# A change to a kernel

A Trainium2 kernel in raw Bass. Each change is traced through the code before it is run; then its result is given, and at the end why.

## The inputs

The reference program's inputs, by name, type and shape:

~~~text
x: float32 [8, 256, 512]
ctx_2048: float32 [8, 256, 512]
g_xattn: float32 [1]
g_ffn: float32 [1]
L0_xattn_time_decay: float32 [512]
L0_xattn_time_first: float32 [512]
L0_ffn_Wg: float32 [512, 4]
L0_ffn_bg: float32 [4]
L0_ffn_W1: float32 [4, 512, 2048]
L0_ffn_W2: float32 [4, 2048, 512]
~~~

## The kernel

This version passes the check below. Parts that the changes do not touch are left out, as marked.

~~~python
from contextlib import ExitStack
import math
import numpy as np
import concourse.bass as bass
from concourse import mybir
P = 128
BATCH, SEQ, D = 8, 256, 512
N = BATCH * SEQ
E, H, TOPK = 4, 2048, 2
CAP = N // E
TT = N // P
CT = D // P
HT = H // P
ST = CAP // P
SPT = SEQ // P
GROUPS = (1, 2, 2, 2, 1)
NG = len(GROUPS)
FIRST = tuple(SPT * sum(GROUPS[:g]) for g in range(NG + 1))
UNITS = NG * CT
UN = 2 * SEQ
RING = 8
SHIFT = 7.5
DIGIT = 3
LANES = 1 << DIGIT
ROUNDS = 10
Q = P // (E * LANES)
HB = 4
WARM = 12
FAR = 10000.0
EPS = 1e-5
START = 4
U_LEAST = -62.0
H_LESS = 512.0
ALU = mybir.AluOpType
ACT = mybir.ActivationFunctionType
AX = mybir.AxisListType
# ... lines 37 to 41 left out
RMAX = bass.bass_isa.ReduceOp.max
C_ID, C_TRI, C_GRP, C_IOTA, C_TOK, C_RESET, C_ONE, C_LANE = 0, 128, 256, 384, 512, 528, 656, 664
C_ALL = C_LANE + ROUNDS
S_TD, S_GATE, S_WG, S_BG = 0, 2 * CT, 2 * CT + 2, 2 * CT + 2 + CT * E
S_ALL = S_BG + E
def shift(r):
    return DIGIT * (ROUNDS - 1 - r)
def tiles_of(g):
    return range(FIRST[g], FIRST[g + 1])
def runs(a, b):
    cuts = [a] + [t for t in range(a + 1, b) if t % RING == 0] + [b]
    return list(zip(cuts[:-1], cuts[1:]))
def group_of(tile):
    return max(g for g in range(NG) if FIRST[g] <= tile)
STATS = {0: (2, 3), 1: (4, 5), 2: (6, 7), 3: (8, 9), 4: (10, 11), 5: (12, 13), 8: (14,), 9: (15,)}
EDGE1 = (0, 2, 4, 6, 10, 14, 16)
SCALES1 = {0: 1, 1: 2, 3: 3, 5: 4, 9: 5}
ROWS_IN = {0: (2, 3), 1: (4, 5), 3: (6,), 4: (7,), 5: (8, 9), 6: (10,), 7: (11,), 8: (12,), 9: (13,),
# ... lines 60 to 62 left out
SUMS = (10, 11, 14, 15)
EDGE2 = (0, 2, 6, 10, 13, 16)
COPY_AT = CT * (NG - 1)
def rows_out(step):
    g = step // CT - 1
    if g < 0:
        return []
    k = step % CT
    tiles = tiles_of(g)
    return [tiles[k]] if k < len(tiles) else []
def constant_table():
    t = np.zeros((P, C_ALL), np.float32)
    t[:, C_ID:C_ID + P] = np.eye(P)
    t[:, C_TRI:C_TRI + P] = np.triu(np.ones((P, P)), 1)
    t[:, C_GRP:C_GRP + P] = np.kron(np.ones((Q, Q)), np.kron(np.eye(E), np.ones((LANES, LANES))))
    t[:, C_ONE:C_ONE + LANES] = np.tile(np.eye(LANES), (P // LANES, 1))
    t[:, C_IOTA:C_IOTA + P] = np.arange(P)
    t[:, C_TOK:C_TOK + TT] = np.arange(TT)[None] * P + np.arange(P)[:, None]
    t[:, C_RESET:C_RESET + 2 * E * TT] = (np.arange(2 * E * TT) % TT != 0)
    lane = np.arange(P, dtype=np.int32)[:, None] % LANES
    t[:, C_LANE:] = np.concatenate([lane << shift(r) for r in range(ROUNDS)], 1).astype(np.int32).view(np.float32)
    return t
def program(nc, x, ctx_in, w1, w2, scalars, consts, out):
    xn2_table = nc.dram_tensor("xn2_table", (N, D), F32, kind="Internal").ap()
# ... lines 87 to 94 left out
    with stack:
        def sb(name, shape, dt=F32):
            return stack.enter_context(nc.sbuf_tensor(name, shape, dt))
        def sem(name):
            return stack.enter_context(nc.semaphore(name))
# ... lines 100 to 104 left out
        ident = cst[:, C_ID:C_ID + P]
# ... lines 106 to 119 left out
        def part(home, at, dims, dt=F32):
            cols = math.prod(dims)
            words = cols * (2 if dt in (F16, BF16) else 4) // 4
            v = home[:, at[0]:at[0] + words]
            at[0] += words
            v = v if dt == F32 else v.bitcast(dt)
            if len(dims) == 2:
                return v.rearrange("p (a b) -> p a b", a=dims[0])
            if len(dims) == 3:
                return v.rearrange("p (a b c) -> p a b c", a=dims[0], b=dims[1])
            return v
# ... lines 131 to 137 left out
        w1_hi = part(early, at, (CT, H), F16)
        w1_lo = part(early, at, (CT, H), F16)
# ... lines 140 to 165 left out
        tok = part(arena, at, (ST, D))
        tok_hi = part(arena, at, (CT, CAP), F16)
        tok_lo = part(arena, at, (CT, CAP), F16)
# ... lines 169 to 172 left out
        hot = part(arena, at, (TT, P), F16)
# ... lines 174 to 203 left out
        flags = sb("flags", [P, 2, E, TT], BF16)
# ... lines 205 to 209 left out
        put = sb("put", [P, E, TT, ST * 4], F16)
# ... lines 211 to 224 left out
        ps = stack.enter_context(nc.psum_tensor("ps", [P, 8, 512], F32))
        PX, PL = 4, 7
        PR = [5, 6] * (TT // 2 - 1) + [3, 0]
        PC, PW, PF, PG, PI = 7, 4, 5, 6, 4
        PT_L = 1
        PH, PY, PT, PT0 = [0, 1, 6, 7], [2, 3], [4, 5], [2, 3, 4, 5]
# ... lines 231 to 302 left out
        b_taken = sem("list_taken")
        c_tok = [sem(f"tokens_landed_{k}") for k in range(ST)]
        c_tokt = sem("tokens_transposed")
        c_tokhi = sem("token_hi_ready")
        c_toklo = sem("token_lo_ready")
        c_wtop = sem("weight_top_ready")
        c_w1sum = sem("w1_magnitudes_summed")
        c_hsc = sem("h_scale_steps")
        c_wall = sem("weight_top_shared")
        c_topt = sem("weight_top_transposed")
        c_first = sem("all_reduce_loaded")
        c_w2sum = sem("w2_magnitudes_summed")
        c_wpow = sem("weight_power_ready")
        c_wpow2 = sem("weight_power_bounded")
        c_wpow3 = sem("weight_power_inverted")
        c_down = sem("weight_scale_ready")
        c_w1hi = sem("w1_hi_ready")
        c_w1lo = sem("w1_lo_ready")
        c_w2hi = sem("w2_hi_ready")
        c_w2lo = sem("w2_lo_ready")
        c_h = sem("h_in_psum")
        c_gelu = sem("gelu_ready")
        c_hhi = sem("h_hi_ready")
        c_hlo = sem("h_lo_ready")
        c_y = sem("y_in_psum")
        c_yscs = sem("yscale_steps")
        c_yout = sem("y_rows_ready")
        c_add = [sem("rows_added_0"), sem("rows_added_1")]
        def start(eng, *sems):
            for x in sems:
                eng.sem_inc(x, START)
        passed = {name: sem(f"passed_{name}") for name in ("pe", "act", "pool", "dve")}
        def hold(eng, name):
            eng.sem_inc(passed[name], 1)
        def pair(u, first, last):
            both = ps[:, 2 * (u % 2):2 * (u % 2) + 2, :].rearrange("p b s -> p (b s)")
            return both[:, first:last]
        def piece_of(t):
            return t if t < SPT else t // 2 + 1 if t < FIRST[2] else FIRST[2] // 2 + group_of(t) - 1
        def length(u):
            return GROUPS[u // CT] * SEQ
        def starts(ap, u):
            return ap.rearrange("p (b s) -> p b s", s=SEQ)[:, :, 0:1]
        block = stack.enter_context(nc.Block())
        @block.sync
        def _(sp):
            def rows_of(v, first, last):
                return v[:, first:last, :]
            for t in range(SPT):
                sp.dma_start(x_sb[:, t:t + 1, :], rows_of(x_v, t, t + 1)).then_inc(s_x[piece_of(t)], 16)
            sp.dma_start(cst[:, 0:C_TRI], consts[:, 0:C_TRI]).then_inc(s_id, 16)
            sp.wait_ge(s_x[piece_of(SPT - 1)], 16)
            for t in range(FIRST[1], FIRST[2], 2):
                sp.dma_start(x_sb[:, t:t + 2, :], rows_of(x_v, t, t + 2)).then_inc(s_x[piece_of(t)], 16)
            a, b = FIRST[1], FIRST[2]
            sp.dma_start(c_sb[:, a:b, :], rows_of(c_v, a, b)).then_inc(s_c[1], 16)
            sp.dma_start(cst[:, C_TRI:], consts[:, C_TRI:]).then_inc(s_cst, 16)
            a, b = FIRST[2], FIRST[3]
            sp.dma_start(x_sb[:, a:b, :], rows_of(x_v, a, b)).then_inc(s_x[piece_of(a)], 16)
            sp.dma_start(c_sb[:, a:RING, :], rows_of(c_v, a, RING)).then_inc(s_c[2], 16)
            for g in range(3, NG):
                a, b = FIRST[g], FIRST[g + 1]
                sp.dma_start(x_sb[:, a:b, :], rows_of(x_v, a, b)).then_inc(s_x[piece_of(a)], 16)
            start(sp, s_w1, s_w2)
            sp.wait_ge(s_m, FIRST[3] - RING)
            sp.dma_start(c_sb[:, 0:FIRST[3] - RING, :], rows_of(c_v, RING, FIRST[3])).then_inc(s_c[3], 16)
            sp.wait_ge(s_m, FIRST[4] - RING)
# ... lines 370 to 373 left out
            def store_x1(g):
                a, b = FIRST[g], FIRST[g + 1]
                sp.wait_ge(s_x1, b)
                sp.dma_start(out_v[:, a:b, :], x_sb[:, a:b, :]).then_inc(s_x1st[g], 16)
            def store_xn2(g):
                a, b = FIRST[g], FIRST[g + 1]
                sp.wait_ge(s_xn2, b)
                for i, j in runs(a, b):
                    sp.dma_start(xn2_v[:, i:j, :], xn2[:, i % RING:i % RING + j - i, :]).then_inc(s_xn2st[g], 16)
            def first_w2(k, groups):
                for g in groups:
                    sp.wait_ge(s_x1st[g], 16)
                a, b = k * HT // CT, (k + 1) * HT // CT
                sp.dma_start(w2_raw[:, a:b, :], w2_v[:, 0, a:b, :]).then_inc(s_w2q[k], 16)
            for g in range(NG - 2):
# ... lines 389 to 397 left out
            first_w2(3, (4,))
            with sp.Fori(1, E) as e:
                sp.wait_ge(c_w1hi, START + e * CT)
                sp.wait_ge(c_w1lo, START + e * CT)
                sp.dma_start(w1_raw[:, :, :], w1_v[:, bass.ds(e, 1)].rearrange("p a k h -> p (a k) h")).then_inc(s_w1, 16)
                sp.wait_ge(c_w2hi, START + e * HT)
                sp.wait_ge(c_w2lo, START + e * HT)
                sp.dma_start(w2_raw[:, :, :], w2_v[:, bass.ds(e, 1)].rearrange("p a t d -> p (a t) d")).then_inc(s_w2, 16)
        @block.tensor
        def _(pe):
            start(pe, b_prefix, c_tokt, c_h, c_y)
            def kv(u):
                g, ct = u // CT, u % CT
                if u >= 2:
                    pe.wait_ge(s_den if GROUPS[g] > 1 else s_num, u - 1)
                for i, t in enumerate(tiles_of(g)):
                    if ct == 0:
# ... lines 415 to 418 left out
                for i, t in enumerate(tiles_of(g)):
                    if ct == 0:
                        pe.wait_ge(s_m, t + 1)
                    last = nc.tensor.transpose(pair(u, i * P, (i + 1) * P), mv[:, t % RING, ct * P:(ct + 1) * P], ident)
                last.then_inc(s_kv, 1)
            def xt(u):
                g, ct = u // CT, u % CT
                if u >= 1:
                    pe.wait_ge(s_x1t, u)
                for i, t in enumerate(tiles_of(g)):
                    last = nc.tensor.transpose(ps[:, PX, i * P:(i + 1) * P], x_sb[:, t, ct * P:(ct + 1) * P], ident)
                last.then_inc(s_xt, 1)
            def residual_rows(t):
                g = group_of(t)
                part_t = slice((t - FIRST[g]) * P, (t - FIRST[g] + 1) * P)
                pe.wait_ge(s_x1t, CT * (g + 1))
                if 2 <= t < FIRST[NG - 1]:
                    pe.wait_ge(s_x1, t - 1)
                for k in range(CT):
                    last = nc.tensor.transpose(ps[:, PR[t], k * P:(k + 1) * P], x1t[:, g % 2, k, part_t], ident)
                last.then_inc(s_row, 1)
            def router(u):
                g, ct, q = u // CT, u % CT, u // CT % (NG - 1)
                cols = slice(0, length(u)) if g < NG - 1 else slice(UN - length(u), UN)
                pe.wait_ge(s_x1t, u + 1)
                if u == 0:
                    pe.wait_ge(setup_d, 6)
                if u == COPY_AT:
                    pe.wait_ge(s_ltc, 1)
                nc.tensor.matmul(ps[32 * q:32 * q + E, PL, cols], wg_c[:, ct, :], x1t[:, g % 2, ct, 0:length(u)],
                                 start=ct == 0, stop=ct == CT - 1).then_inc(s_lgu, 1)
            def router_rows(part):
                pe.wait_ge(s_ltc, part + 1)
                for b in (2 * part, 2 * part + 1):
                    last = nc.tensor.transpose(ps[:, PT_L, b * P:(b + 1) * P], lgt[:, b * P:(b + 1) * P], ident)
                last.then_inc(s_ltt, 1)
            pe.wait_ge(s_id, 16)
            kv(0)
# ... lines 457 to 459 left out
            for k in range(CT):
                last = nc.tensor.matmul(ps[:, PL, 0:E], ones32[:, :], wg_raw[:, k, :], start=k == 0, stop=k == CT - 1)
            last.then_inc(setup_p, 1)
            for u in range(UNITS):
                if u + 2 < UNITS:
# ... lines 465 to 475 left out
            router_rows(1)
            def top_everywhere(count, m, bank):
                pe.wait_ge(c_wtop, START + count)
                nc.tensor.transpose(ps[:, bank, 0:P], wtop[:, m:m + 1].to_broadcast([P, P]), ident).then_inc(c_topt, 1)
            for i in range(TT // Q):
                if i % (TT // Q // 2) == 0:
                    pe.wait_ge(b_wide, i // (TT // Q // 2) + 1)
                last = nc.tensor.transpose(ps[:, 0, i * P:(i + 1) * P], prob_x[:, i, :], ident)
            last.then_inc(b_lanes, 1)
            for r in range(ROUNDS):
                pe.wait_ge(b_spot, r + 1)
                nc.tensor.matmul(ps[:, PC, 0:LANES], group16[:, :], spot[:, :], start=True, stop=True).then_inc(b_lane_n, 1)
                if r == 0:
                    top_everywhere(1, 0, PW)
            pe.wait_ge(b_thr, 1)
            nc.tensor.transpose(ps[:, PW, 0:P], base[:, 0:1].bitcast(F32).to_broadcast([P, P]), ident).then_inc(b_thrall, 1)
            pe.wait_ge(b_flags, START + 2)
            f = flags[:, :, :, :].rearrange("p a e t -> p (a e t)")
            nc.tensor.matmul(ps[:, PF, 0:2 * E * TT], tri16[:, :], f, start=True, stop=True).then_inc(b_prefix, 1)
            nc.tensor.matmul(ps[:, PG, 0:2 * E * TT], ones16[:, :], f, start=True, stop=True).then_inc(b_prefix, 1)
            for t in range(TT):
                if t % (TT // 2) == 0:
                    pe.wait_ge(b_hot, t // (TT // 2) + 1)
                last = nc.tensor.matmul(ps[:, PI, 0:ST * 4], hot[:, t, :], put[:, 0, t, :], start=t == 0, stop=t == TT - 1)
            last.then_inc(b_hotused, 1)
            def next_list(e):
                for t in range(TT):
                    if t % (TT // 2) == 0:
                        pe.wait_ge(b_hot, e * 2 + t // (TT // 2) + 3)
                    last = nc.tensor.matmul(ps[:, PI, 0:ST * 4], hot[:, t, :],
                                            put[:, bass.ds(e + 1, 1), t, :].rearrange("p a c -> p (a c)"),
                                            start=t == 0, stop=t == TT - 1)
                last.then_inc(b_hotused, 1)
            def tokens(done, blocks):
                for s in range(ST):
                    pe.wait_ge(c_tok[s], (done + 1) * 16)
                pe.wait_ge(b_taken, done * 2 + 2)
                for k in blocks:
                    if k >= 2:
                        pe.wait_ge(c_tokhi, START + done * CT + k - 1)
                        pe.wait_ge(c_toklo, START + done * CT + k - 1)
                    for s in range(ST):
                        last = nc.tensor.transpose(ps[:, PT[k % 2], s * P:(s + 1) * P], tok[:, s, k * P:(k + 1) * P], ident)
                    last.then_inc(c_tokt, 1)
            def keep_warm(count):
                for k in range(count):
                    nc.tensor.matmul(ps[:, PH[0], :], w1_hi[:, 0, 0:P], w1_hi[:, 0, 0:CAP], start=True, stop=True)
            def first_tokens():
                pe.wait_ge(c_w1hi, START + CT)
                keep_warm(WARM)
                pe.wait_ge(b_taken, 2)
                for s in range(ST):
                    if s > 0:
                        keep_warm(2)
                    pe.wait_ge(c_tok[s], 16)
                    for k in range(CT):
                        last = nc.tensor.transpose(ps[:, PT0[k], s * P:(s + 1) * P], tok[:, s, k * P:(k + 1) * P], ident)
                        if s == ST - 1:
                            last.then_inc(c_tokt, 1)
            def up_product(e):
                pe.wait_ge(c_w1hi, START + (e + 1) * CT)
                hold(pe, "pe")
                with pe.Fori(0, HT // HB) as g:
                    pe.wait_ge(c_w1lo, START + e * CT + g + 1)
                    for q in range(HB):
                        pe.wait_ge(c_gelu, START + e * HT + g * HB + q - HB + 1)
                        at = bass.ds((g * HB + q) * P, P)
                        n = 0
                        for k in range(CT):
                            if q == 0:
                                pe.wait_ge(c_tokhi, START + e * CT + k + 1)
                                pe.wait_ge(c_toklo, START + e * CT + k + 1)
                            for w, t in ((w1_hi, tok_hi), (w1_hi, tok_lo), (w1_lo, tok_hi)):
                                last = nc.tensor.matmul(ps[:, PH[q], :], w[:, k, at], t[:, k, :],
                                                        start=n == 0, stop=n == 3 * CT - 1)
                                n += 1
                        last.then_inc(c_h, 1)
            def down_block(e, s):
                pe.wait_ge(c_yout, START + e * ST + max(s - 1, 0))
                for t in range(HT):
                    if s == 0:
                        pe.wait_ge(c_hhi, START + e * HT + t + 1)
                        pe.wait_ge(c_hlo, START + e * HT + t + 1)
                        pe.wait_ge(c_w2hi, START + e * HT + t + 1)
                        pe.wait_ge(c_w2lo, START + e * HT + t + 1)
                    for n, (h, w) in enumerate(((h_hi, w2_hi), (h_hi, w2_lo), (h_lo, w2_hi))):
                        last = nc.tensor.matmul(ps[:, PY[s % 2], :], h[:, t, s * P:(s + 1) * P], w[:, t, :],
                                                start=t == 0 and n == 0, stop=t == HT - 1 and n == 2)
                last.then_inc(c_y, 1)
            top_everywhere(2, 1, PC)
            first_tokens()
            with pe.Fori(0, E - 1) as e:
                up_product(e)
                next_list(e)
                down_block(e, 0)
                down_block(e, 1)
                tokens(e + 1, (0, 1))
                down_block(e, 2)
                tokens(e + 1, (2, 3))
                down_block(e, 3)
            up_product(E - 1)
            for s in range(ST):
                down_block(E - 1, s)
        @block.scalar
        def _(act):
            act.dma_start(small[:, :], scalars).then_inc(s_small, 16)
            for t in range(SPT):
                act.dma_start(c_sb[:, t:t + 1, :], c_v[:, t:t + 1, :]).then_inc(s_c0[t], 16)
            nc.scalar.preload_act_table(ACT.Tanh)
            act.wait_ge(s_small, 16)
            nc.scalar.activation(tgate[:, :], gates, ACT.Tanh).then_inc(setup_a, 1)
            nc.scalar.preload_act_table_set("natural_log_exp_and_others")
            def first_scale(t):
                act.wait_ge(s_mv1, t + 1)
                nc.scalar.activation(var1[:, t:t + 1], mv1[:, t, 1:2], ACT.Ln, bias=eps[:, :]).then_inc(s_lnv, 1)
                act.wait_ge(s_lnv, t + 1)
                nc.scalar.activation(r1[:, t:t + 1], var1[:, t:t + 1], ACT.Exp, scale=-0.5).then_inc(s_r0, 1)
            def set_decay(k, part):
                act.wait_ge(s_zero, k + 1)
                v = decay[:, k, part * UN:(part + 1) * UN].rearrange("p (b s) -> p b s", s=SEQ)[:, :, 1:SEQ]
                nc.scalar.activation(v, v, ACT.Identity, bias=chan[:, 1, k:k + 1]).then_inc(s_decay, 1)
            def exp_rows(t):
                if t < SPT:
                    act.wait_ge(s_nb0, t + 1)
                    act.wait_ge(s_r0, t + 1)
                else:
                    act.wait_ge(s_nb, 2 * max(g for g in range(len(EDGE1)) if EDGE1[g] <= t))
                if t >= RING:
                    act.wait_ge(s_kv, CT * (group_of(t - RING) + 1))
                nc.scalar.activation(ek[:, t % RING, :], x_sb[:, t, :], ACT.Exp,
                                     bias=nb1[:, t:t + 1], scale=r1[:, t:t + 1]).then_inc(s_ek, 1)
# ... lines 607 to 618 left out
            for k in range(CT):
                set_decay(k, 0)
            start(act, c_tokhi, c_w1hi, c_w2hi, c_gelu, c_w2sum, c_w1sum)
            def take_rows(t):
                act.wait_ge(s_row, t + 1)
                if t >= FIRST[NG - 1]:
                    act.wait_ge(s_bn2, t - EDGE2[NG - 1] + 1)
                nc.scalar.activation(x_sb[:, t, :], ps[:, PR[t], :], ACT.Copy, accum_out=sum2[:, t:t + 1]).then_inc(s_x1, 1)
            def sum_squares(t):
                act.wait_ge(s_x1, t + 1)
                nc.scalar.activation(neg2[:, t:t + 1], sum2[:, t:t + 1], ACT.Copy, scale=-1.0 / D).then_inc(s_neg2, 1)
                act.wait_ge(s_neg2, t + 1)
                nc.scalar.activation(square[:, :], x_sb[:, t, :], ACT.Square, bias=neg2[:, t:t + 1],
                                     accum_out=sq2[:, t:t + 1]).then_inc(s_sq2, 1)
            def one_over_den(u):
                cols = slice(0, length(u))
                act.wait_ge(s_den, u + 1)
                if u >= 2:
                    act.wait_ge(s_y, u - 1)
                nc.scalar.activation(rden[:, u % 2, cols], den[:, u % 2, cols], ACT.Ln,
                                     scale=chan[:, 5, u % CT:u % CT + 1]).then_inc(s_ln, 1)
                act.wait_ge(s_ln, u + 1)
                nc.scalar.activation(rden[:, u % 2, cols], rden[:, u % 2, cols], ACT.Exp, scale=-1.0).then_inc(s_r, 1)
            def router_copy(part):
                act.wait_ge(s_lgu, COPY_AT if part == 0 else UNITS)
                some = slice(part * UN // 2, (part + 1) * UN // 2)
                nc.scalar.copy(lgt[:, some], ps[:, PL, some]).then_inc(s_ltc, 1)
            def w1_half_row(j):
                act.wait_ge(s_w1, START + 16)
                if j >= 2:
                    act.wait_ge(c_w1sum, START + j - 1)
                nc.scalar.activation(burnt[:, j % 2, :], w1_raw[:, j // 2, j % 2 * (H // 2):(j % 2 + 1) * (H // 2)], ACT.Abs,
                                     scale=1.0 / H, accum_out=wmax[:, 0, j:j + 1]).then_inc(c_w1sum, 1)
# ... lines 652 to 675 left out
            def w1_high(e):
                act.wait_ge(c_down, START + 2 * e + 1)
                for k in range(CT):
                    nc.scalar.activation(w1_hi[:, k, :], w1_raw[:, k, :], ACT.Copy, scale=down[:, 0:1]).then_inc(c_w1hi, 1)
            def w1_magnitudes(e):
                act.wait_ge(s_w1, START + (e + 1) * 16)
                act.wait_ge(c_hlo, START + e * HT)
                for k in range(CT):
                    act.wait_ge(c_w1sum, START + 2 * CT + (e - 1) * CT + max(k - 1, 0))
                    nc.scalar.activation(spent[:, k % 2, :], w1_raw[:, k, :], ACT.Abs, scale=1.0 / H,
                                         accum_out=wmax[:, 0, k:k + 1]).then_inc(c_w1sum, 1)
            def w2_magnitudes(e, parts=range(CT)):
                act.wait_ge(c_hlo, START + e * HT)
                if not isinstance(e, int) or e > 0:
                    act.wait_ge(s_w2, START + e * 16)
                for k in parts:
                    if isinstance(e, int) and e == 0:
                        act.wait_ge(s_w2q[k], 16)
                    some = w2_raw[:, k * HT // CT:(k + 1) * HT // CT, :].rearrange("p a b -> p (a b)")
                    act.wait_ge(c_w2sum, START + e * CT + max(k - 1, 0))
                    nc.scalar.activation(spent[:, k % 2, :], some, ACT.Abs, scale=1.0 / (HT * D // CT),
                                         accum_out=wmax[:, 1, k:k + 1]).then_inc(c_w2sum, 1)
            def token_high(done, blocks, bank=PT * 2):
                for k in blocks:
                    act.wait_ge(c_tokt, START + done * CT + k + 1)
                    nc.scalar.copy(tok_hi[:, k, :], ps[:, bank[k], :]).then_inc(c_tokhi, 1)
            def gelu_and_w2(e):
                act.wait_ge(c_down, START + 2 * e + 2)
                act.wait_ge(c_y, START + e * ST)
                hold(act, "act")
                with act.Fori(0, HT // HB) as g:
                    for q in range(HB):
                        at = g * HB + q
                        nc.scalar.activation(w2_hi[:, bass.ds(at, 1), :].rearrange("p a d -> p (a d)"),
                                             w2_raw[:, bass.ds(at, 1), :].rearrange("p a d -> p (a d)"),
                                             ACT.Copy, scale=down[:, 1:2]).then_inc(c_w2hi, 1)
                        act.wait_ge(c_h, START + e * HT + at + 1)
                        act.wait_ge(c_hlo, START + e * HT + g * HB + q - HB + 1)
                        nc.scalar.activation(h_f[:, q, :], ps[:, PH[q], :], ACT.Gelu,
                                             scale=up[:, 0:1]).then_inc(c_gelu, 1)
            nc.scalar.preload_act_table(ACT.Gelu)
            act.wait_ge(s_kv, UNITS)
            act.wait_ge(s_m, TT)
            w2_magnitudes(0, (0, 1))
            w1_high(0)
            w2_magnitudes(0, (2, 3))
            token_high(0, range(CT), PT0)
            with act.Fori(0, E - 1) as e:
                gelu_and_w2(e)
                act.wait_ge(c_h, START + (e + 1) * HT)
                w1_magnitudes(e + 1)
                w1_high(e + 1)
                token_high(e + 1, (0, 1))
                w2_magnitudes(e + 1)
                token_high(e + 1, (2, 3))
            gelu_and_w2(E - 1)
        @block.gpsimd
        def _(pool):
            start(pool, c_wall)
            nc.gpsimd.memset(mhalf[:, :], -0.5).then_inc(s_mhalf, 1)
            pool.wait_ge(s_mhalf, 1)
            nc.gpsimd.tensor_scalar(var2[:, :], mhalf[:, :], 1.0, None, ALU.add).then_inc(s_mhalf, 1)
            pool.wait_ge(s_mhalf, 2)
            def scales1(g):
                some = slice(EDGE1[g], EDGE1[g + 1])
                pool.wait_ge(s_mv1, EDGE1[g + 1])
                hold(pool, "pool")
                nc.gpsimd.tensor_scalar(var1[:, some], mv1[:, some, 1], EPS, None, ALU.add).then_inc(s_var1, 1)
                pool.wait_ge(s_var1, g)
                nc.gpsimd.tensor_tensor(r1[:, some], var1[:, some], mhalf[:, some], ALU.pow).then_inc(s_r1, 1)
                pool.wait_ge(s_r1, g)
                nc.gpsimd.tensor_tensor(nb1[:, some], mv1[:, some, 0], r1[:, some], ALU.mult).then_inc(s_nb, 1)
                pool.wait_ge(s_nb, 2 * g - 1)
                nc.gpsimd.tensor_scalar(nb1[:, some], nb1[:, some], -1.0, -SHIFT, ALU.mult, ALU.add).then_inc(s_nb, 1)
            def m_rows(t):
                if t < FIRST[2]:
                    pool.wait_ge(s_c[1], 16)
                elif t < RING:
                    pool.wait_ge(s_c[2], 16)
                else:
                    pool.wait_ge(s_c[group_of(t) + 1 if t >= FIRST[3] else 3], 16)
                pool.wait_ge(s_ek, t + 1)
                if t == SPT:
                    pool.wait_ge(s_m, SPT)
                hold(pool, "pool")
                nc.gpsimd.tensor_tensor(mv[:, t % RING, :], ek[:, t % RING, :], c_sb[:, t % RING, :], ALU.mult).then_inc(s_m, 1)
            def quotient(u):
                cols = slice(0, length(u))
                pool.wait_ge(s_r, u + 1)
                pool.wait_ge(s_num, u + 1)
                if u >= 2:
                    pool.wait_ge(s_x1t, u - 1)
                nc.gpsimd.tensor_tensor(y_a[:, u % 2, cols], num[:, u % 2, cols], rden[:, u % 2, cols], ALU.mult).then_inc(s_y, 1)
            def scales2(g):
                some = slice(EDGE2[g], EDGE2[g + 1])
                if g < NG - 1:
                    pool.wait_ge(s_sq2, EDGE2[g + 1])
                    hold(pool, "pool")
                    nc.gpsimd.tensor_scalar(var2[:, some], sq2[:, some], 1.0 / D, EPS, ALU.mult, ALU.add).then_inc(s_var2, 1)
                else:
                    pool.wait_ge(s_mv2, EDGE2[g + 1] - EDGE2[g])
                    hold(pool, "pool")
                    nc.gpsimd.tensor_scalar(var2[:, some], mv2[:, :, 1], EPS, None, ALU.add).then_inc(s_var2, 1)
                pool.wait_ge(s_var2, g + 1)
                nc.gpsimd.tensor_tensor(r2_all[:, some], var2[:, some], mhalf[:, some], ALU.pow).then_inc(s_r2, 1)
                if g == NG - 1:
                    nc.gpsimd.tensor_scalar(neg2[:, some], mv2[:, :, 0], -1.0, None, ALU.mult).then_inc(s_neg2, 1)
            def norm2(t):
                pool.wait_ge(s_r2, max(g for g in range(NG) if EDGE2[g] <= t) + 1)
                if t >= EDGE2[NG - 1]:
                    pool.wait_ge(s_neg2, EDGE2[NG - 1] + 1)
                if t >= RING:
                    g = group_of(t - RING)
                    pool.wait_ge(s_xn2st[g], 16 * len(runs(FIRST[g], FIRST[g + 1])))
                hold(pool, "pool")
                nc.gpsimd.tensor_scalar(xn2[:, t % RING, :], x_sb[:, t, :], neg2[:, t:t + 1], r2_all[:, t:t + 1],
                                        ALU.add, ALU.mult).then_inc(s_xn2, 1)
# ... lines 793 to 806 left out
            def share_top(count, m):
                pool.wait_ge(c_wtop, START + count)
                pool.wait_ge(c_wpow, START + count - 1)
                hold(pool, "pool")
                nc.gpsimd.partition_all_reduce(wall[:, m:m + 1], wtop[:, m:m + 1], P, RMAX).then_inc(c_wall, 1)
            def gather(e):
                pool.wait_ge(b_taken, 2 * e + 1)
                hold(pool, "pool")
                for s in range(ST):
                    nc.gpsimd.indirect_dma_start(tok[:, s, :], None, xn2_table,
                                                 bass.IndirectOffsetOnAxis(ap=idx[:, e, s:s + 1], axis=0),
                                                 bounds_check=N - 1, compute_op=ALU.bypass).then_inc(c_tok[s], 16)
            def scatter(e, tiles):
                for s in tiles:
                    pool.wait_ge(c_yout, START + e * ST + s + 1)
                    hold(pool, "pool")
                    nc.gpsimd.indirect_dma_start(out_rows, bass.IndirectOffsetOnAxis(ap=idx[:, e, s:s + 1], axis=0),
                                                 y_c[:, s % 2, :], None,
                                                 bounds_check=N - 1, compute_op=ALU.add).then_inc(c_add[s % 2], 16)
            def added(e):
                for n in range(2):
                    pool.wait_ge(c_add[n], (e + 1) * 16 * ST // 2)
# ... lines 829 to 837 left out
            for e in range(E - 1):
                pool.wait_ge(c_tokt, START + (e + 1) * CT)
                gather(e + 1)
                share_top(2 * e + 3, 0)
# ... lines 842 to 848 left out
        def _(dve):
# ... lines 850 to 852 left out
            def moments(t):
                dve.wait_ge(s_x[piece_of(t)], 16)
                nc.vector.bn_stats(bn1[:, t, :], x_sb[:, t, :]).then_inc(s_bn1, 1)
            def gather_moments(t):
                dve.wait_ge(s_bn1, t + 1)
                nc.vector.bn_aggr(mv1[:, t, :], bn1[:, t, :]).then_inc(s_mv1, 1)
            def scan(u):
                size = 2 * length(u)
                dve.wait_ge(s_kv, u + 1)
                if u < CT or u == CT:
                    dve.wait_ge(s_decay, u + 1 if u < CT else 2 * CT)
                if u >= 2:
                    dve.wait_ge(s_num, u - 1)
                nc.vector.tensor_tensor_scan(state[:, u % 2, 1:size + 1], decay[:, u % CT, 0:size], pair(u, 0, size),
                                             0.0, ALU.mult, ALU.add).then_inc(s_scan, 1)
            def set_starts(u):
                size = 2 * length(u)
                dve.wait_ge(s_scan, u + 1)
                nc.vector.tensor_copy(starts(state[:, u % 2, 0:size], u), starts(pair(u, 0, size), u)).then_inc(s_fix, 1)
            def sums(u):
                n, size, c = u % 2, length(u), chan[:, 3, u % CT:u % CT + 1]
                dve.wait_ge(s_fix, u + 1)
                if u >= 2:
                    dve.wait_ge(s_ln, u - 1)
                nc.vector.scalar_tensor_tensor(den[:, n, 0:size], state[:, n, size:2 * size], c, pair(u, size, 2 * size),
                                               ALU.mult, ALU.add).then_inc(s_den, 1)
                if u >= 2:
                    dve.wait_ge(s_y, u - 1)
                nc.vector.scalar_tensor_tensor(num[:, n, 0:size], state[:, n, 0:size], c, pair(u, 0, size),
                                               ALU.mult, ALU.add).then_inc(s_num, 1)
            def residual(u):
                g, ct, size = u // CT, u % CT, length(u)
                dve.wait_ge(s_y, u + 1)
                dve.wait_ge(s_xt, u + 1)
                if g >= 2:
                    dve.wait_ge(s_row, FIRST[g - 1])
                    dve.wait_ge(s_lgu, CT * (g - 1))
                nc.vector.scalar_tensor_tensor(x1t[:, g % 2, ct, 0:size], y_a[:, u % 2, 0:size], chan[:, 6, ct:ct + 1],
                                               ps[:, PX, 0:size], ALU.mult, ALU.add).then_inc(s_x1t, 1)
            def clear_decay(k):
                nc.vector.memset(decay[:, k, :], 0.0).then_inc(s_zero, 1)
            def first_shift(t):
                dve.wait_ge(s_neg0, t + 1)
                dve.wait_ge(s_r0, t + 1)
                nc.vector.tensor_scalar(nb1[:, t:t + 1], r1[:, t:t + 1], neg2[:, t:t + 1], -SHIFT, ALU.mult, ALU.add).then_inc(s_nb0, 1)
            def negated_mean(t):
                dve.wait_ge(s_mv1, t + 1)
                nc.vector.tensor_scalar(neg2[:, t:t + 1], mv1[:, t, 0:1], -1.0, None, ALU.mult).then_inc(s_neg0, 1)
            def first_m_rows(t):
                dve.wait_ge(s_c0[t], 16)
                dve.wait_ge(s_ek, t + 1)
                nc.vector.tensor_tensor(mv[:, t, :], ek[:, t, :], c_sb[:, t, :], ALU.mult).then_inc(s_m, 1)
# ... lines 905 to 909 left out
            dve.wait_ge(s_small, 16)
            nc.vector.tensor_scalar(chan[:, 2, :], td[:, 1, :], U_LEAST, None, ALU.max).then_inc(setup_d, 1)
            dve.wait_ge(setup_d, 3)
            nc.vector.tensor_scalar(chan[:, 4, :], chan[:, 2, :], 0.0, SHIFT, ALU.min, ALU.add).then_inc(setup_d, 1)
# ... lines 914 to 923 left out
            dve.wait_ge(setup_a, 5)
            nc.vector.tensor_scalar(chan[:, 6, :], chan[:, 5, :], tgate[:, 0:1], None, ALU.mult).then_inc(setup_d, 1)
            for u in range(UNITS):
                scan(u)
# ... lines 928 to 935 left out
                if u == 0:
# ... lines 937 to 939 left out
                    nc.vector.tensor_tensor(wg_c[:, :, :], wg_raw[:, :, :], wg_mean[:, :].unsqueeze(1).to_broadcast([P, CT, E]),
                                            ALU.subtract).then_inc(setup_d, 1)
            residual(UNITS - 1)
            for i, t in enumerate(range(EDGE2[NG - 1], TT)):
# ... lines 944 to 953 left out
            def step(ins, of=1):
                steps[0] += of
                ins.then_inc(b_dve, 1)
                dve.wait_ge(b_dve, steps[0])
            def over_experts(ap):
                return ap.unsqueeze(2).to_broadcast([P, TT, E])
# ... lines 960 to 976 left out
            step(nc.vector.tensor_reduce(lmax[:, :], lg[:, :, :], AX.X, ALU.max))
            nc.vector.tensor_tensor(pex[:, :, :], lg[:, :, :], over_experts(lmax[:, :]), ALU.subtract).then_inc(b_shift, 1)
            mine = lg[:, :, :].unsqueeze(3).to_broadcast([P, TT, E, E])
            theirs = lg[:, :, :].unsqueeze(2).to_broadcast([P, TT, E, E])
# ... lines 981 to 1001 left out
            def widest(count, m, bank):
                dve.wait_ge(c_topt, count)
                nc.vector.tensor_reduce(wall[:, m:m + 1], ps[:, bank, 0:P], AX.X, ALU.max).then_inc(c_wall, 1)
            def power_of(count, m):
                dve.wait_ge(c_wall, START + count)
                nc.vector.tensor_scalar(wpow[:, m:m + 1].bitcast(I32), wall[:, m:m + 1].bitcast(I32), 0x7F800000, None,
                                        ALU.bitwise_and).then_inc(c_wpow, 1)
            def bounded_power(count, m):
                dve.wait_ge(c_wpow, START + count)
                nc.vector.tensor_scalar(wpow[:, m:m + 1], wpow[:, m:m + 1], 2.0 ** -100, 0.125, ALU.max, ALU.mult).then_inc(c_wpow2, 1)
            def scales_of(count, m):
                dve.wait_ge(c_wpow2, START + count)
                nc.vector.tensor_copy(up[:, m:m + 1], wpow[:, m:m + 1]).then_inc(c_wpow3, 1)
                nc.vector.reciprocal(down[:, m:m + 1], wpow[:, m:m + 1]).then_inc(c_down, 1)
            def h_scales(n):
                dve.wait_ge(c_wpow2, START + 2 * n + 1)
                nc.vector.tensor_scalar(h_up[:, :], wpow[:, 0:1], H_LESS, None, ALU.mult).then_inc(c_hsc, 1)
                dve.wait_ge(c_hsc, START + 2 * n + 1)
                nc.vector.reciprocal(h_down[:, :], h_up[:, :]).then_inc(c_hsc, 1)
                dve.wait_ge(c_hsc, START + 2 * n + 2)
            def power_scale(count, m):
                power_of(count, m)
                bounded_power(count, m)
                scales_of(count, m)
                dve.wait_ge(c_down, START + count)
# ... lines 1027 to 1044 left out
            def lane(r):
                return cst[:, C_LANE + r:C_LANE + r + 1].bitcast(I32)
# ... lines 1047 to 1053 left out
            for r in range(ROUNDS):
                if r == 0:
                    bound = cst[:, C_LANE:C_LANE + 1]
                else:
                    dve.wait_ge(b_cand, r)
                    bound = cand[:, 0:1].bitcast(F32)
                nc.vector.tensor_scalar(scratch, spread, bound, None, ALU.is_ge, ALU.add, accum_out=cnt[:, 0:1]).then_inc(b_cnt, 1)
                if r == 1:
                    nc.vector.tensor_copy(base[:, 0:1], digit[:, 0:1]).then_inc(b_base, 1)
# ... lines 1063 to 1067 left out
                dve.wait_ge(b_cnt, r + 1)
                nc.vector.tensor_scalar(spot[:, :], cst[:, C_ONE:C_ONE + LANES], cnt[:, 0:1], None, ALU.mult).then_inc(b_spot, 1)
                between(r)
                dve.wait_ge(b_lane_n, r + 1)
# ... lines 1072 to 1084 left out
            thr_b = ps[:, PW, 0:E * LANES].rearrange("p (e l) -> p e l", e=E)[:, :, 0:1].to_broadcast([P, E, TT])
            nc.vector.tensor_tensor(flags[:, 0], prob_e, thr_b, ALU.is_gt).then_inc(b_flags, 1)
            nc.vector.tensor_tensor(flags[:, 1], prob_e, thr_b, ALU.is_equal).then_inc(b_flags, 1)
            dve.wait_ge(b_prefix, START + 2)
            step(nc.vector.tensor_copy(tot[:, :], ps[:, PG, 0:2 * E * TT]))
# ... lines 1090 to 1097 left out
            step(nc.vector.scalar_tensor_tensor(posi[:, :, :], pos[:, 0], FAR, pos[:, 1], ALU.add, ALU.add))
            nc.vector.tensor_scalar(slot_b[:, :, :], posi[:, :, :], P - 1, None, ALU.bitwise_and).then_inc(b_dve, 1)
            step(nc.vector.tensor_scalar(slot_a[:, :, :], posi[:, :, :], 7, None, ALU.logical_shift_right), 2)
            step(nc.vector.tensor_tensor(in_a[:, :, :, :], slot_a[:, :, :].unsqueeze(3).to_broadcast([P, E, TT, ST]),
                                         cst[:, C_IOTA:C_IOTA + ST].unsqueeze(1).unsqueeze(1).to_broadcast([P, E, TT, ST]),
                                         ALU.is_equal))
            def slots(e):
                nc.vector.tensor_tensor(put[:, e, :, :].rearrange("p t (a c) -> p t a c", a=ST),
                                        in_a[:, e].unsqueeze(3).to_broadcast([P, TT, ST, 4]),
                                        vals[:, e].unsqueeze(2).to_broadcast([P, TT, ST, 4]), ALU.mult)
                if e >= 1:
                    dve.wait_ge(b_hotused, e)
                for n in range(2):
                    half = slice(n * TT // 2, (n + 1) * TT // 2)
                    nc.vector.tensor_tensor(hot[:, half, :],
                                            cst[:, C_IOTA:C_IOTA + P].unsqueeze(1).to_broadcast([P, TT // 2, P]),
                                            slot_b[:, e, half].unsqueeze(2).to_broadcast([P, TT // 2, P]),
                                            ALU.is_equal).then_inc(b_hot, 1)
            def take_list(e):
                dve.wait_ge(b_hotused, e + 1)
                lists = ps[:, PI, 0:ST * 4].rearrange("p (a c) -> p a c", a=ST)
                nc.vector.tensor_copy(idx[:, e, :], lists[:, :, 0]).then_inc(b_taken, 1)
                nc.vector.tensor_copy(kept[:, 0, :], lists[:, :, 3]).then_inc(b_p, 1)
                dve.wait_ge(b_p, e * 2 + 1)
                nc.vector.scalar_tensor_tensor(kept[:, 1, :], kept[:, 0, :], 1.0 / 2048, lists[:, :, 2], ALU.mult, ALU.add).then_inc(b_p, 1)
                dve.wait_ge(b_p, e * 2 + 2)
                nc.vector.scalar_tensor_tensor(plist[:, e, :], kept[:, 1, :], 1.0 / 2048, lists[:, :, 1], ALU.mult, ALU.add).then_inc(b_taken, 1)
            def w1_top(e):
                dve.wait_ge(c_w1sum, START + 2 * CT + e * CT)
                nc.vector.tensor_reduce(wtop[:, 0:1], wmax[:, 0, 0:CT], AX.X, ALU.max).then_inc(c_wtop, 1)
            def w2_top(e):
                dve.wait_ge(c_w2sum, START + (e + 1) * CT)
                nc.vector.tensor_reduce(wtop[:, 1:2], wmax[:, 1, 0:CT], AX.X, ALU.max).then_inc(c_wtop, 1)
            def w1_low(e, parts):
                dve.wait_ge(c_w1hi, START + (e + 1) * CT)
                for q in parts:
                    some = slice(q * CAP, (q + 1) * CAP)
                    nc.vector.scalar_tensor_tensor(w1_lo[:, :, some], w1_raw[:, :, some], down[:, 0:1], w1_hi[:, :, some],
                                                   ALU.mult, ALU.subtract).then_inc(c_w1lo, 1)
            def token_low(done, blocks, bank=PT * 2):
                for k in blocks:
                    dve.wait_ge(c_tokhi, START + done * CT + k + 1)
                    nc.vector.tensor_tensor(tok_lo[:, k, :], ps[:, bank[k], :], tok_hi[:, k, :], ALU.subtract).then_inc(c_toklo, 1)
            def halves_of_h_and_w2(e, first, last):
                hold(dve, "dve")
                with dve.Fori(first, last) as g:
                    for q in range(HB):
                        at = g * HB + q
                        one = bass.ds(at, 1)
                        def row(ap):
                            return ap[:, one, :].rearrange("p a d -> p (a d)")
                        dve.wait_ge(c_w2hi, START + e * HT + at + 1)
                        nc.vector.scalar_tensor_tensor(row(w2_lo), row(w2_raw), down[:, 1:2], row(w2_hi),
                                                       ALU.mult, ALU.subtract).then_inc(c_w2lo, 1)
                        dve.wait_ge(c_gelu, START + e * HT + at + 1)
                        nc.vector.tensor_scalar(row(h_hi), h_f[:, q, :], h_down[:, 0:1], None, ALU.mult).then_inc(c_hhi, 1)
                        dve.wait_ge(c_hhi, START + e * HT + at + 1)
                        nc.vector.scalar_tensor_tensor(row(h_lo), h_f[:, q, :], h_down[:, 0:1], row(h_hi),
                                                       ALU.mult, ALU.subtract).then_inc(c_hlo, 1)
            def row_scale(e):
                nc.vector.tensor_scalar(yscale[:, :], plist[:, e, :], tgate[:, 1:2], h_up[:, 0:1],
                                        ALU.mult, ALU.mult).then_inc(c_yscs, 1)
                dve.wait_ge(c_yscs, START + 2 * e + 1)
                nc.vector.tensor_scalar(yscale[:, :], yscale[:, :], up[:, 1:2], None, ALU.mult).then_inc(c_yscs, 1)
                dve.wait_ge(c_yscs, START + 2 * e + 2)
            def take_y(e, s):
                dve.wait_ge(c_y, START + e * ST + s + 1)
                if e > 0 or s >= 2:
                    dve.wait_ge(c_add[s % 2], 16 * (e * (ST // 2) + s // 2))
                nc.vector.tensor_scalar(y_c[:, s % 2, :], ps[:, PY[s % 2], :], yscale[:, s:s + 1], None, ALU.mult).then_inc(c_yout, 1)
            slots(0)
            take_list(0)
            w2_top(0)
            widest(2, 1, PC)
            power_scale(2, 1)
            h_scales(0)
            dve.wait_ge(c_tok[1], 16)
            w1_low(0, (0,))
            token_low(0, range(CT), PT0)
            w1_low(0, (1, 2, 3))
            for e in range(E - 1):
                dve.wait_ge(c_y, START + e * ST)
                halves_of_h_and_w2(e, 0, 2)
                slots(e + 1)
                halves_of_h_and_w2(e, 2, HT // HB)
                take_list(e + 1)
                row_scale(e)
                take_y(e, 0)
                w1_top(e + 1)
                power_scale(e * 2 + 3, 0)
                h_scales(e + 1)
                w1_low(e + 1, (0, 1))
                take_y(e, 1)
                token_low(e + 1, (0, 1))
                w1_low(e + 1, (2, 3))
                take_y(e, 2)
                token_low(e + 1, (2, 3))
                w2_top(e + 1)
                power_scale(e * 2 + 4, 1)
                take_y(e, 3)
            dve.wait_ge(c_y, START + (E - 1) * ST)
            halves_of_h_and_w2(E - 1, 0, HT // HB)
            row_scale(E - 1)
            for s in range(ST):
                take_y(E - 1, s)
_INS = ["x", "ctx_2048", "L0_ffn_W1", "L0_ffn_W2"]
def scalar_table(inputs):
    def channels(a):
        return np.asarray(a).reshape(CT, P, -1).transpose(1, 0, 2).reshape(P, -1)
    def same(a):
        return np.broadcast_to(np.asarray(a).reshape(1, -1), (P, np.asarray(a).size))
    return np.ascontiguousarray(np.concatenate([
        channels(inputs["L0_xattn_time_decay"]), channels(inputs["L0_xattn_time_first"]), same(inputs["g_xattn"]),
        same(inputs["g_ffn"]), channels(inputs["L0_ffn_Wg"]), same(inputs["L0_ffn_bg"])], 1))
def kernel(**inputs):
    import concourse.bacc as bacc
    from concourse.bass_utils import run_bass_kernel_spmd
    nc = bacc.Bacc("TRN2", target_bir_lowering=False, num_devices=1)
    arrays, args = {}, []
    for name in _INS:
        a = np.ascontiguousarray(inputs[name])
        arrays[f"in_{name}"] = a
        args.append(nc.dram_tensor(f"in_{name}", a.shape, mybir.dt.from_np(a.dtype), kind="ExternalInput").ap())
    arrays["in_scalars"] = scalar_table(inputs)
    args.append(nc.dram_tensor("in_scalars", (P, S_ALL), F32, kind="ExternalInput").ap())
    arrays["in_constants"] = constant_table()
    args.append(nc.dram_tensor("in_constants", (P, C_ALL), F32, kind="ExternalInput").ap())
    args.append(nc.dram_tensor("result", (BATCH, SEQ, D), F32, kind="ExternalOutput").ap())
    program(nc, *args)
    r = run_bass_kernel_spmd(nc, [arrays], core_ids=[0])
    return r.results[0]["result"]
~~~

## The check

Each version is built for the chip and then run in the instruction-level simulator with its race detector on. The run must end, and the outputs must be finite and agree with the reference within bounds. A version can fail by a data race, a semaphore race, a deadlock, NaN or inf, wrong values, a read of memory that it has not written, or a refusal by the build. The simulator fills memory that was never written with NaN and refuses most reads of bytes that still belong to an earlier tile.

## Change 1, to the kernel above

~~~diff
--- before.py
+++ after.py
@@ -339,6 +339,12 @@
             return both[:, first:last]
         def piece_of(t):
             return t if t < SPT else t // 2 + 1 if t < FIRST[2] else FIRST[2] // 2 + group_of(t) - 1
+        def half_tile(s, k):
+            return ps[:, PT0[s // 2 * 2 + k // 2], (k % 2 * 2 + s % 2) * P:(k % 2 * 2 + s % 2 + 1) * P]
+        def half_pair(n):
+            first = n // 2 * CAP // 2
+            return (ps[:, PT0[n], :].rearrange("p (a c) -> p a c", a=2),
+                    (slice(None), slice(n % 2 * 2, n % 2 * 2 + 2), slice(first, first + CAP // 2)))
         def length(u):
             return GROUPS[u // CT] * SEQ
         def starts(ap, u):
@@ -502,8 +508,9 @@
                 for t in range(TT):
                     if t % (TT // 2) == 0:
                         pe.wait_ge(b_hot, e * 2 + t // (TT // 2) + 3)
-                    last = nc.tensor.matmul(ps[:, PI, 0:ST * 4], hot[:, t, :],
-                                            put[:, bass.ds(e + 1, 1), t, :].rearrange("p a c -> p (a c)"),
+                    some = put[:, e + 1, t, :] if isinstance(e, int) else \
+                        put[:, bass.ds(e + 1, 1), t, :].rearrange("p a c -> p (a c)")
+                    last = nc.tensor.matmul(ps[:, PI, 0:ST * 4], hot[:, t, :], some,
                                             start=t == 0, stop=t == TT - 1)
                 last.then_inc(b_hotused, 1)
             def tokens(done, blocks):
@@ -522,6 +529,7 @@
                     nc.tensor.matmul(ps[:, PH[0], :], w1_hi[:, 0, 0:P], w1_hi[:, 0, 0:CAP], start=True, stop=True)
             def first_tokens():
                 pe.wait_ge(c_w1hi, START + CT)
+                top_everywhere(2, 1, PC)
                 keep_warm(WARM)
                 pe.wait_ge(b_taken, 2)
                 for s in range(ST):
@@ -529,13 +537,34 @@
                         keep_warm(2)
                     pe.wait_ge(c_tok[s], 16)
                     for k in range(CT):
-                        last = nc.tensor.transpose(ps[:, PT0[k], s * P:(s + 1) * P], tok[:, s, k * P:(k + 1) * P], ident)
-                        if s == ST - 1:
+                        last = nc.tensor.transpose(half_tile(s, k), tok[:, s, k * P:(k + 1) * P], ident)
+                        if s % 2 == 1 and k % 2 == 1:
                             last.then_inc(c_tokt, 1)
-            def up_product(e):
+            def first_group():
+                def product(w, t, k, q, cols, **flags):
+                    return nc.tensor.matmul(ps[:, PH[q], cols], w[:, k, q * P:(q + 1) * P], t[:, k, cols], **flags)
+                pe.wait_ge(c_wall, START + 2)
+                for half in range(2):
+                    cols = slice(half * CAP // 2, (half + 1) * CAP // 2)
+                    for k in range(CT):
+                        if k % 2 == 0:
+                            pe.wait_ge(c_tokhi, START + 2 * half + k // 2 + 1)
+                        for q in range(HB):
+                            product(w1_hi, tok_hi, k, q, cols, start=half == 0 and k == 0, stop=False)
+                    for k in range(CT):
+                        if k % 2 == 0:
+                            pe.wait_ge(c_toklo, START + 2 * half + k // 2 + 1)
+                        for q in range(HB):
+                            product(w1_hi, tok_lo, k, q, cols, start=False, stop=False)
+                pe.wait_ge(c_w1lo, START + 1)
+                for q in range(HB):
+                    for k in range(CT):
+                        last = product(w1_lo, tok_hi, k, q, slice(0, CAP), start=False, stop=k == CT - 1)
+                    last.then_inc(c_h, 1)
+            def up_product(e, first=0):
                 pe.wait_ge(c_w1hi, START + (e + 1) * CT)
                 hold(pe, "pe")
-                with pe.Fori(0, HT // HB) as g:
+                with pe.Fori(first, HT // HB) as g:
                     pe.wait_ge(c_w1lo, START + e * CT + g + 1)
                     for q in range(HB):
                         pe.wait_ge(c_gelu, START + e * HT + g * HB + q - HB + 1)
@@ -562,10 +591,7 @@
                         last = nc.tensor.matmul(ps[:, PY[s % 2], :], h[:, t, s * P:(s + 1) * P], w[:, t, :],
                                                 start=t == 0 and n == 0, stop=t == HT - 1 and n == 2)
                 last.then_inc(c_y, 1)
-            top_everywhere(2, 1, PC)
-            first_tokens()
-            with pe.Fori(0, E - 1) as e:
-                up_product(e)
+            def next_expert(e):
                 next_list(e)
                 down_block(e, 0)
                 down_block(e, 1)
@@ -573,6 +599,13 @@
                 down_block(e, 2)
                 tokens(e + 1, (2, 3))
                 down_block(e, 3)
+            first_tokens()
+            first_group()
+            up_product(0, 1)
+            next_expert(0)
+            with pe.Fori(1, E - 1) as e:
+                up_product(e)
+                next_expert(e)
             up_product(E - 1)
             for s in range(ST):
                 down_block(E - 1, s)
@@ -719,7 +752,9 @@
             w2_magnitudes(0, (0, 1))
             w1_high(0)
             w2_magnitudes(0, (2, 3))
-            token_high(0, range(CT), PT0)
+            for n in range(CT):
+                act.wait_ge(c_tokt, START + n + 1)
+                nc.scalar.copy(tok_hi[half_pair(n)[1]], half_pair(n)[0]).then_inc(c_tokhi, 1)
             with act.Fori(0, E - 1) as e:
                 gelu_and_w2(e)
                 act.wait_ge(c_h, START + (e + 1) * HT)
@@ -1171,10 +1206,11 @@
             widest(2, 1, PC)
             power_scale(2, 1)
             h_scales(0)
-            dve.wait_ge(c_tok[1], 16)
-            w1_low(0, (0,))
-            token_low(0, range(CT), PT0)
-            w1_low(0, (1, 2, 3))
+            for n in range(CT):
+                dve.wait_ge(c_tokhi, START + n + 1)
+                there = half_pair(n)[1]
+                nc.vector.tensor_tensor(tok_lo[there], half_pair(n)[0], tok_hi[there], ALU.subtract).then_inc(c_toklo, 1)
+            w1_low(0, (0, 1, 2, 3))
             for e in range(E - 1):
                 dve.wait_ge(c_y, START + e * ST)
                 halves_of_h_and_w2(e, 0, 2)
~~~

### Trace

1. The hunks in order.
   - Helpers `half_tile` and `half_pair` map onto PSUM banks `PT0` = 2, 3, 4, 5.
   - `next_list` gains a form for an integer `e`.
   - `first_tokens` now contains `top_everywhere(2, 1, PC)` (bank 7), new transpose targets, and `c_tokt` increments at odd s and odd k.
   - `first_group` is new. It uses banks `PH` = 0, 1, 6, 7 and semaphores `c_wall`, `c_tokhi`, `c_toklo`, `c_w1lo`, `c_h`.
   - `up_product` gains `first`.
   - The PE outer loop peels e = 0 into `next_expert(0)`.
   - ACT's first `token_high` becomes four half-pair copies.
   - DVE's first `token_low` becomes four half-pair subtractions. The wait on `c_tok[1]` goes, and `w1_low(0, ...)` moves behind them.

2. Does the layout agree between writer and readers?
   - `half_tile(0,0)` is bank 2, columns 0:128. `(1,0)` is bank 2, 128:256. `(0,1)` is bank 2, 256:384. `(1,1)` is bank 2, 384:512.
   - `half_pair(0)` views bank 2 as a=2, c=256 and targets k 0:2, tokens 0:256. Here a is k and c is s·128, which matches.
   - A later case: `half_tile(2,3)` is bank `PT0[2+1]` = 5, columns 256:384. `half_pair(3)` has `first = 3 // 2 * 512 // 2` = 256 and k 2:4, so a=1 is k=3 and c=0:128 is token 256 on, which matches.
   - Shapes are [128, 2, 256] on both sides. The PSUM operand is read by ACT and DVE only, DVE takes one PSUM input, and the fp16 outputs are in SBUF.

3. Does each `c_tokt` step mean a finished bank? The increments come at (s,k) = (1,1), (1,3), (3,1), (3,3), for banks 2, 3, 4, 5, each after that bank's other three tiles. The Trainium skill's TensorE page says matmuls complete in program order, so step n+1 covers bank n. ACT reads bank 2 while PE writes bank 3, a different bank. The total is still 4, and `gather(1)` waits for `START + CT`, met only at the last transpose. So `tok` is not overwritten early.

4. Can DVE and ACT meet in one bank? ACT copies bank n and increments `c_tokhi`, and DVE waits for `START + n + 1` before reading bank n. ACT is then on bank n+1 or later. The removed `c_tok[1]` wait is covered through `c_tokt` and `c_tokhi`. The transposes into banks 4 and 5 follow `pe.wait_ge(b_taken, 2)`, after DVE's last read of the list in bank 4. Closed.

5. Does moving `top_everywhere(2, ...)` make a cycle? It now sits behind `c_w1hi >= START + CT`. Its own wait, `c_wtop >= START + 2`, comes from `w2_top(0)`, which needs `c_w2sum` at START+4. ACT reaches that only in `w2_magnitudes(0, (2, 3))`, issued after `w1_high(0)`. The added wait is therefore implied already. DVE then waits in `widest(2, 1, PC)` for PE, which is waiting on nothing later in DVE. No cycle.

6. Can `first_group` write a bank someone still reads? Bank 7 for q=3 was read by `widest(2, 1, PC)`. Its `c_wall` increment brings START+2, and PE waits `c_wall, START + 2` before the first product. Could the pool's `share_top(3)` supply that value? It waits for `c_wtop >= START + 3`, which DVE gives in `w1_top(1)`, after `widest(2)` and after work depending on PE's products. No. Bank 6 (`PG`) and bank 1 (`PT_L`) feed the routing steps before `take_list(0)`, and `c_wtop` START+2 follows that on DVE. Some of these reads are in left-out lines, but the printed bank-6 read is in a waited `step`. Bank 0 was last written by PE's own `keep_warm`.

7. Are the partial-bank accumulations right? For each q, half 0 and k=0 has `start=True` on columns 0:256. The Trainium skill's PSUM page says this clears the bits of the whole 2 KiB bank in the written quadrants. M is 128, so all four quadrants are covered. Half 0 then adds 7 products. Half 1 and k=0 has `start=False` on 256:512: bits are clear, so it overwrites despite the `keep_warm` data in bank 0, and the later ones add. The last four products cover 0:512, where every bit is set. Each column receives 4 hi·hi, 4 hi·lo and 4 lo·hi, the same twelve as before. No second start falls in a bank inside the group.

8. Is every operand of `first_group` written?
   - Half 0: k=0 waits `c_tokhi` START+1 (k 0:2, tokens 0:256) and k=2 waits START+2. Half 1 waits START+3 and START+4.
   - `c_toklo` follows the same numbers.
   - `w1_lo` columns q·128 up to 512 are the first `w1_low` part, under `c_w1lo` START+1.
   - `w1_hi` is covered by START+CT in `first_tokens`.

9. What of `c_h` and the loop after it? `first_group` gives four increments, one per q after that bank's final product. ACT's g=0 trip waits START+1 to START+4. `up_product(0, 1)` runs g = 1, 2, 3. At g=1, q=0 it waits `c_gelu >= START + 1`, ACT's read of bank 0. At g=3, q=3 it waits START+12. `c_h` reaches START+16 in all, as `act.wait_ge(c_h, START + (e + 1) * HT)` needs. The `c_w1lo` waits are START+2 to START+4.

10. Does DVE's new order block anything? The subtractions need only `c_tokhi`, which PE and ACT supply before any need of `c_w1lo`. Then `w1_low(0, (0, 1, 2, 3))` gives four steps, and PE's `c_w1lo` waits are met. `halves_of_h_and_w2(0, ...)` follows, as before.

11. Is the peeled expert the same? `next_list(0)` uses `put[:, 1, t, :]`, shape [128, 16], like the dynamic slice, with `b_hot` waits 3 and 4 from `slots(1)`. Its writes to bank 4 follow `c_tokhi` START+4 and `c_toklo` START+4, so both readers of the first tokens are done. `down_block` writing banks 2 and 3 is covered alike. `tokens(1, ...)` waits `c_tok` 32 and `b_taken` 4. The loop then runs e = 1, 2, then `up_product(3)`. Four experts in total.

12. Do the earlier writes hit aliased memory? ACT now fills `tok_hi` after s=1 rather than s=3. Only the `tok` gathers for s=2, 3 are newly concurrent, and `tok`, `tok_hi` and `tok_lo` are successive parts of the arena. Other arena overlays are left out, but the DVE chain up to `w2_top(0)` precedes both.

13. Weighing: no fault found. The riskiest new access is the bank 7 write in `first_group` while DVE may read the broadcast maximum, closed by `pe.wait_ge(c_wall, START + 2)`. The half-bank start is next, closed by bank-wide clearing. What remains open is left-out aliasing. The forecast is a pass.

Verdict before the run: it passes the check (chance of passing: 88 in 100).

### Result

The version passed the check. It also gave the right result on a Trainium2 chip.

## Why change 1 passed

A near version failed with a data race:

~~~text
PsumBankConflict: PSUM bank conflict (core 0): PE WRITE(ps) and the earlier DVE READ(ps) both use PSUM bank 7, partitions 0-31, and nothing orders them: the earlier instruction is DVE instruction #277 and engine PE is only synchronized with DVE instructions through #276.
Prior Instruction I-4337 : DVE TensorReduce wait:S[weight_top_transposed]>=2 out=[dt.float32@wall_set+1:[[2, 128], [1, 1]]] in=[dt.float32@ps_set+3584:[[4096, 128], [1, 128]]] op=AluOpType.max axis=AxisListType.X  update:S[weight_top_shared]++1
[cut]
~~~

From that version to this one:

~~~diff
--- before.py
+++ after.py
@@ -544,4 +544,5 @@
                 def product(w, t, k, q, cols, **flags):
                     return nc.tensor.matmul(ps[:, PH[q], cols], w[:, k, q * P:(q + 1) * P], t[:, k, cols], **flags)
+                pe.wait_ge(c_wall, START + 2)
                 for half in range(2):
                     cols = slice(half * CAP // 2, (half + 1) * CAP // 2)
@@ -550,5 +551,5 @@
                             pe.wait_ge(c_tokhi, START + 2 * half + k // 2 + 1)
                         for q in range(HB):
-                            product(w1_hi, tok_hi, k, q, cols, start=k == 0, stop=False)
+                            product(w1_hi, tok_hi, k, q, cols, start=half == 0 and k == 0, stop=False)
                     for k in range(CT):
                         if k % 2 == 0:
~~~

The fragile place is bank 7, which is both `PC` and `PH[3]`. `widest(2, 1, PC)` on DVE reads it, and the q = 3 product of `first_group` is the next write.

In the kernel before the change, every first product sat behind `pe.wait_ge(c_toklo, ...)`. DVE issues `token_low(0, ...)` after `widest(2, 1, PC)` and its waited scale steps, so that wait ordered the read as well. `first_group` starts on `c_tokhi` alone, which is ACT's count and does not cover that DVE read.

`pe.wait_ge(c_wall, START + 2)` restores the order, because `widest` attaches the `c_wall` increment to the reduce itself. The near version lacks this line. Its message names that reduce (`weight_top_shared`, `ps_set+3584`, the start of bank 7) against a PE write. The message gives the deciding rule, and the Trainium skill's PSUM page agrees: two engines on one bank and quadrant need an order.

The second differing line, `start=half == 0 and k == 0`, keeps half 1 from clearing the whole bank's bits. By the same page a second start would make the later `w1_lo` product overwrite columns 0:256. That effect was not run on its own, since the near version's report is of the race.

The trace in hindsight. The forecast was right. Step 6 decided it: it found the DVE read of bank 7 and closed it with the `c_wall` wait, the very line whose absence raced. Step 7 closed the half-bank start by bank-wide clearing, recounted as twelve products per column. Steps 6 and 12 rested partly on left-out lines: the last readers of bank 1, and the arena overlays. The pass settles both for the simulator, and the separate chip run gave the right result.

To carry over. When an accumulation is started earlier by waiting on one engine's count instead of another's, list the last reader of every PSUM bank it writes and find a wait that covers that read, not only earlier instructions of that reader's engine. When one accumulation fills the bank in column halves and later products add to both, check that only its first matmul in that bank has `start` set.
